# A change to a kernel

A Trainium2 kernel in Tile for eight cores. Each change is traced through the code before it is run; then its result is given, and at the end why.

## The inputs

From the reference program:

~~~python
kernel_name = 'mk_seq_preln_d1_jaxref_r8_d914cf'
_drawn_inputs = setup_float32
def setup_float32(seed: int=0):
    np.random.seed(seed)
    _w = jnp.asarray
    def _L0_attn_setup():
        import jax, jax.numpy as jnp
        import numpy as np
        N_HEADS = 16
        HEAD_DIM = 64
        DIM = 128
        BATCH = 2
        SEQ = 256
        key = jax.random.key(0)
        ks = jax.random.split(key, 6)
        hd = N_HEADS * HEAD_DIM
        scale_in = 1.0 / np.sqrt(DIM)
        scale_out = 1.0 / np.sqrt(hd)
        return {'x': jax.random.normal(ks[0], (BATCH, SEQ, DIM), dtype=jnp.float32), 'Wq': jax.random.normal(ks[1], (DIM, hd), dtype=jnp.float32) * scale_in, 'Wk': jax.random.normal(ks[2], (DIM, hd), dtype=jnp.float32) * scale_in, 'Wv': jax.random.normal(ks[3], (DIM, hd), dtype=jnp.float32) * scale_in, 'Wo': jax.random.normal(ks[4], (hd, DIM), dtype=jnp.float32) * scale_out, 'bo': jnp.zeros((DIM,), dtype=jnp.float32)}
    _L0_attn_in = _L0_attn_setup()
    def _L0_ffn_setup():
        import jax, jax.numpy as jnp
        import numpy as np
        NUM_EXPERTS = 160
        TOP_K = 8
        ROUTED_SCALE = 2.5
        HIDDEN = 128
        INTER = 64
        key = jax.random.key(0)
        ks = jax.random.split(key, 7)
        B, S = (1, 256)
        return {'hidden_states': jax.random.normal(ks[0], (B, S, HIDDEN), dtype=jnp.float32), 'router_w': jax.random.normal(ks[1], (NUM_EXPERTS, HIDDEN), dtype=jnp.float32) * 0.02, 'expert_bias': jnp.zeros((NUM_EXPERTS,), dtype=jnp.float32), 'w_gate': jax.random.normal(ks[2], (NUM_EXPERTS, INTER, HIDDEN), dtype=jnp.float32) * 0.02, 'w_down': jax.random.normal(ks[3], (NUM_EXPERTS, HIDDEN, INTER), dtype=jnp.float32) * 0.02, 'w_gate_shared': jax.random.normal(ks[4], (INTER, HIDDEN), dtype=jnp.float32) * 0.02, 'w_down_shared': jax.random.normal(ks[5], (HIDDEN, INTER), dtype=jnp.float32) * 0.02}
    _L0_ffn_in = _L0_ffn_setup()
    _d = {'L0_attn_x': _L0_attn_in['x'], 'L0_attn_Wq': _L0_attn_in['Wq'], 'L0_attn_Wk': _L0_attn_in['Wk'], 'L0_attn_Wv': _L0_attn_in['Wv'], 'L0_attn_Wo': _L0_attn_in['Wo'], 'L0_attn_bo': _L0_attn_in['bo'], 'L0_ffn_router_w': _L0_ffn_in['router_w'], 'L0_ffn_expert_bias': _L0_ffn_in['expert_bias'], 'L0_ffn_w_gate': _L0_ffn_in['w_gate'], 'L0_ffn_w_down': _L0_ffn_in['w_down'], 'L0_ffn_w_gate_shared': _L0_ffn_in['w_gate_shared'], 'L0_ffn_w_down_shared': _L0_ffn_in['w_down_shared']}
    _x0 = _d['L0_attn_x']
    _d['L0_attn_x'] = jax.random.normal(jax.random.fold_in(jax.random.key(0), 1), (16, 256, 128), dtype=_x0.dtype)
    del _x0
    return _d
def setup_float32(seed=0):
    import zlib
    import numpy as np
    out = dict(_drawn_inputs(seed))
    spreads = {'L0_attn_bo': (0.0, 0.1), 'L0_ffn_expert_bias': (0.0, 0.578)}
    factors = {'L0_ffn_router_w': 3.685,
     'L0_ffn_w_gate': 3.522,
     'L0_ffn_w_down': 3.508,
     'L0_ffn_w_gate_shared': 3.117,
     'L0_ffn_w_down_shared': 3.07}
    for name, (base, spread) in spreads.items():
        noise = np.random.default_rng([zlib.crc32(name.encode()), seed]).standard_normal(out[name].shape)
        drawn = base * np.exp(spread * noise) if base else spread * noise
        out[name] = jnp.asarray(drawn.astype(out[name].dtype))
    for name, factor in factors.items():
        out[name] = (out[name] * factor).astype(out[name].dtype)
    return out
def setup_inputs():
    return {k: jnp.asarray(v).astype(jnp.bfloat16) for k, v in setup_float32(0).items()}
~~~

## The kernel

This version passes the check below.

~~~python
import re
import concourse.bass as bass
from concourse import mybir
from concourse.masks import make_identity
BF = mybir.dt.bfloat16
F32 = mybir.dt.float32
ACTF = mybir.ActivationFunctionType
ALU = mybir.AluOpType
AX = mybir.AxisListType
ORDER = """
Ln1 xT0 xTc0 Lo1 k00 q02 k00e q00 q02e k03 q00e q03 Lm1 k03e k01 A0 q03e k01e q01 E0 v11 q01e v01 xT1 A3 v01e v11e v00 E3 xTc1 A1 v00e v10
k02 E1 v10e wg1 q11 wg1e A4 k02e k10 E4 q11e q10 v21 k10e A2 q10e wg0 v21e E2 k13 B3 k13e B0 wg0e A6 Na3 Na0 A12 Nb3 E6 q13 Nb0 B2 q13e wd0
E12 B1 Na2 wd0e B4 A5 Na1 Na4 Nb1 A11 E5 Nb2 k11 Nb4 v20 T0 k11e v20e wd1 E11 T0e q12 k12 q12e A7 A13 k12e E7 B6 O0 wd1e E13 Na6 B5 X0 v31
Nb6 A9 Na5 La0 v31e v30 A14 E9 v30e B7 sw Nb5 E14 B12 Na7 swc A8 Lb0 B13 Nb7 E8 R0 A15 Na12 Na13 Rc0 B11 Nb13 E15 L0 B8 Na11 Lg0 A10 Nb12 T1
Th0 Ka0 E10 G0 Na8 T1e Pb0 B10 U0 Nb11 O1 Nb8 Kb0 G1 X1 Na10 B9 La1 B15 C0 Na9 Nb10 U1 Nb9 G2 Na15 Lb1 B14 C0e U2 R1 G3 Nb15 T2 Na14 U3 Nb14
G4 Rc1 T2e L1 S11 S10 U4 G5 Lg1 T3 Ka1 Ss0 U5 G6 T3e O2 U6 M0 G7 X2 O3 U7 La2 G8 M1 S20 Ss1 D0 Th1 X3 U8 G9 M2 D1 gt0 M3 Pb1 D2 U9 Kb1 G10
Lb2 La3 R2 C1 U10 G11 C1e Rc2 D3 M4 U11 L2 S12 Lb3 G12 Lg2 M5 D4 Ss2 U12 R3 G13 Rc3 M6 L3 S21 D5 U13 Ka2 G14 M7 Th2 D6 U14 M8 G15 D7 Pb2 M9
U15 G16 Sx0 Lg3 D8 M10 U16 G17 Sx1 M11 D9 U17 S13 Kb2 G18 M12 Th3 C2 D10 Pb3 U18 G19 M13 D11 U19 C2e G20 M14 D12 gt1 U20 G21 M15 D13 U21 S22
G22 M16 gt2 D14 U22 Ka3 G23 gs2 D15 Ss3 U23 M17 G24 D16 M18 U24 G25 M19 D17 U25 Sx2 G26 FLa D18 M20 U26 G27 M21 D19 U27 G28 M22 D20 U28 Kb3
D21 M23 G29 M24 C3 G30 U29 C3e D22 U30 D23 M25 G31 M26 G32 U31 gs1 D24 D25 gt3 U32 M27 G33 gs3 D26 U33 M28 D27 F1 G34 M29 D28 U34 M30 G35
D29 M31 U35 D30 M32 G36 gs0 G37 U36 M33 D31 D32 U37 F2 M34 G38 M35 D33 U38 D34 M36 G39 M37 D35 U39 FLb S23 D36 M38 D37 M39 D38 Sx3 D39 FLc
F3 F0
"""
ENG = dict(p.split(":") for p in """
q00e:A k00e:A q01e:D k01e:A q02e:D k02e:A q03e:D k03e:A v00e:D v01e:D v10e:D v11e:A q10e:A k10e:D q11e:D k11e:D q12e:D k12e:D q13e:D k13e:D
v20e:A v21e:D v30e:D v31e:A wg0e:A wd0e:D wg1e:D wd1e:D T0e:D C0e:D T1e:D C1e:D T2e:D C2e:D T3e:D C3e:D
""".split())
SHIFT = 40.0
MESH = ("core_a", "core_b", "hbm")
def input_shard_spec():
    return {
        "L0_attn_x": (MESH, None, None),
        "L0_ffn_w_gate": (MESH, None, None),
        "L0_ffn_w_down": (MESH, None, None),
    }
def kernel(tc, ins, outs):
    nc = tc.nc
    x_in = ins["L0_attn_x"]
    out = outs[0]
    NT, NB, H, D, E, NP = 4, 2, 16, 64, 160, 8
    groups = [list(range(8))]
    from contextlib import ExitStack
    ctx = ExitStack()
    with ctx:
        const = ctx.enter_context(tc.tile_pool(name="const", bufs=1))
        work = ctx.enter_context(tc.tile_pool(name="work", bufs=4))
        pexp = ctx.enter_context(tc.tile_pool(name="pexp", bufs=5))
        cbp = ctx.enter_context(tc.tile_pool(name="cbp", bufs=12))
        moe = ctx.enter_context(tc.tile_pool(name="moe", bufs=3))
        dram = ctx.enter_context(tc.tile_pool(name="dram", bufs=1, space=bass.MemoryType.DRAM))
        ps2 = ctx.enter_context(tc.tile_pool(name="ps2", bufs=2, space=bass.MemoryType.PSUM))
        ps1 = ctx.enter_context(tc.tile_pool(name="ps1", bufs=4, space=bass.MemoryType.PSUM))
        eps = const.tile([128, 1], F32, name="eps")
        sq = const.tile([128, 1], F32, name="sq")
        nc.vector.memset(eps[:], 1e-5)
        nc.scalar.activation(sq[:], eps[:], ACTF.Sqrt)
        x_sb = const.tile([128, NT, 128], BF, name="x_sb")
        nc.sync.dma_start(out=x_sb[:, 0:2, :].rearrange("p t d -> p (t d)"), in_=x_in[0, :, :].rearrange("(p t) d -> p (t d)", t=2))
        nc.scalar.dma_start(out=x_sb[:, 2:4, :], in_=x_in[1, :, :].rearrange("(t p) d -> p t d", t=2))
        wq = const.tile([128, 1024], BF, name="wq")
        wk = const.tile([128, 1024], BF, name="wk")
        wv = const.tile([128, 1024], BF, name="wv")
        nc.scalar.dma_start(out=wq[:], in_=ins["L0_attn_Wq"][:, :])
        nc.sync.dma_start(out=wk[:], in_=ins["L0_attn_Wk"][:, :])
        nc.scalar.dma_start(out=wv[:], in_=ins["L0_attn_Wv"][:, :])
        wg_n = const.tile([128, 10, 128], BF, name="wg_n")
        nc.sync.dma_start(out=wg_n[:], in_=ins["L0_ffn_w_gate"][:, :, :].rearrange("e i h -> (e i) h").rearrange("(p f) h -> p f h", f=10))
        wd_n = const.tile([128, 20, 64], BF, name="wd_n")
        nc.sync.dma_start(out=wd_n[:], in_=ins["L0_ffn_w_down"][:, :, :].rearrange("e h i -> h e i"))
        bo_b = const.tile([128, 128], BF, name="bo_b")
        nc.sync.dma_start(out=bo_b[:], in_=ins["L0_attn_bo"][:].partition_broadcast(128))
        rw_a = const.tile([128, 128], BF, name="rw_a")
        rw_b = const.tile([128, 128], BF, name="rw_b")
        nc.sync.dma_start(out=rw_a[:], in_=ins["L0_ffn_router_w"][0:128, :])
        nc.gpsimd.memset(rw_b[:], 0.0)
        nc.sync.dma_start(out=rw_b[0:32, :], in_=ins["L0_ffn_router_w"][128:160, :])
        wo = const.tile([128, 8, 128], BF, name="wo")
        nc.sync.dma_start(out=wo[:], in_=ins["L0_attn_Wo"][:, :].rearrange("(k p) d -> p k d", p=128))
        wgs = const.tile([128, 128], BF, name="wgs")
        wds = const.tile([128, 128], BF, name="wds")
        nc.gpsimd.memset(wgs[64:128, :], 0.0)
        nc.gpsimd.memset(wds[:, 64:128], 0.0)
        nc.sync.dma_start(out=wgs[0:64, :], in_=ins["L0_ffn_w_gate_shared"][:, :])
        nc.sync.dma_start(out=wds[:, 0:64], in_=ins["L0_ffn_w_down_shared"][:, :])
        eb_b = const.tile([128, E], BF, name="eb_b")
        nc.sync.dma_start(out=eb_b[:], in_=ins["L0_ffn_expert_bias"][:].partition_broadcast(128))
        ident = const.tile([128, 128], BF, name="ident")
        make_identity(nc, ident[:])
        mhalf = const.tile([128, NT], F32, name="mhalf")
        warm = const.tile([128, 512], BF, name="warm")
        va = [[const.tile([128, 8, 65], BF, name=f"va{t}{h}") for h in range(2)] for t in range(NT)]
        xn = const.tile([128, NT, 128], BF, name="xn")
        xnT = [const.tile([128, 256], BF, name=f"xnT{b}") for b in range(NB)]
        wmine = [const.tile([128, 10, 128], BF, name=f"wmine{h}") for h in range(2)]
        wallg = const.tile([128, 8, 1280], BF, name="wallg")
        walld = const.tile([128, 8, 1280], BF, name="walld")
        qT = [[const.tile([128, 2, 256], BF, name=f"qT{b}{h}") for h in range(4)] for b in range(NB)]
        kT = [[const.tile([128, 2, 256], BF, name=f"kT{b}{h}") for h in range(4)] for b in range(NB)]
        xb = [const.tile([128, 128], F32, name=f"xb{g}") for g in range(NT)]
        smallT = const.tile([128, 4, 128], BF, name="smallT")
        x1 = [const.tile([128, 128], F32, name=f"x1{g}") for g in range(NT)]
        gs = [const.tile([128, 1], F32, name=f"gs{g}") for g in range(NT)]
        x2T = [const.tile([128, 128], BF, name=f"x2T{g}") for g in range(NT)]
        rcs = const.tile([128, NT, H], F32, name="rcs")
        ob = [const.tile([128, 2, 128], BF, name=f"ob{b}") for b in range(NB)]
        oall = [const.tile([128, 8, 256], BF, name="oall0")] + [const.tile([64, 8, 2, 128], BF, name=f"oall{i}") for i in (1, 2)]
        cw0 = const.tile([128, 208], BF, name="cw0")
        nc.gpsimd.memset(cw0[:, 160:208], 0.0)
        cdr = [dram.tile([E, 128], BF, name=f"cdr{g}") for g in range(1, NT)]
        cbq = []
        ones = const.tile([128, 128], BF, name="ones")
        good = const.tile([128, 2], BF, name="good")
        goods = const.tile([128, 8, 2], BF, name="goods")
        flag = const.tile([1, 1], mybir.dt.int32, name="flag")
        DQ = [nc.sync]
        st = {}
        def ln_stats(src, n, root=False):
            stt = work.tile([128, n, 6], F32, name="ln_st", tag="ln_st")
            for i in range(n):
                nc.vector.bn_stats(out=stt[:, i, :], in_=src[:, i, :])
            return ln_rest(stt, n, root)
        def ln_rest(stt, n, root=False):
            mv = work.tile([128, n, 2], F32, name="ln_mv", tag="ln_mv")
            for i in range(n):
                nc.vector.bn_aggr(out=mv[:, i, :], in_=stt[:, i, :])
            if root:
                sd = work.tile([128, n], F32, name="ln_sd", tag="ln_sd")
                nc.scalar.activation(sd[:], mv[:, :, 1], ACTF.Sqrt, bias=eps[:])
                return mv, sd
            ve = work.tile([128, n], F32, name="ln_ve", tag="ln_ve")
            nc.vector.tensor_scalar_add(ve[:], mv[:, :, 1], 1e-5)
            rs = work.tile([128, n], F32, name="ln_rs", tag="ln_rs")
            nc.gpsimd.tensor_tensor(out=rs[:], in0=ve[:], in1=mhalf[:, 0:n], op=ALU.pow)
            return mv, rs
        def ln_apply(src, dst, n, mv, rs, eng=nc.vector):
            for i in range(n):
                eng.tensor_scalar(
                    out=dst[:, i, :],
                    in0=src[:, i, :],
                    scalar1=mv[:, i, 0:1],
                    scalar2=rs[:, i : i + 1],
                    op0=ALU.subtract,
                    op1=ALU.mult,
                )
        def evac(n, dst, src):
            if ENG[n] == "A":
                nc.scalar.copy(dst, src)
            else:
                nc.vector.tensor_copy(dst, src)
        def Ln(b):
            stt = st["ln1"] = work.tile([128, 2, 6], F32, name="ln_st", tag="ln_st")
            for i in range(2):
                nc.vector.bn_stats(out=stt[:, i, :], in_=x_sb[:, 2 + i, :])
        def Lo(b):
            st["ln1"] = ln_rest(st["ln1"], 2)
        def Lm(b):
            ln_apply(x_sb[:, 2:4, :], xn[:, 2:4, :], 2, *st.pop("ln1"))
        def xT(b):
            pt = st["xT", b] = ps1.tile([128, 256], BF, name="pt", tag="one")
            for i in range(2):
                nc.tensor.transpose(pt[:, i * 128 : (i + 1) * 128], xn[:, 2 * b + i, :], ident[:])
        def xTc(b):
            nc.vector.tensor_copy(xnT[b][:], st.pop(("xT", b))[:])
        def q(b, u, w=wq, key="q"):
            ps = st[key, b, u] = ps1.tile([128, 2, 256], F32, name="qk", tag="one")
            for j in range(2):
                p = 2 * u + j
                nc.tensor.matmul(ps[:, j, :], lhsT=w[:, p * 128 : (p + 1) * 128], rhs=xnT[b][:], start=True, stop=True)
        def k(b, u):
            q(b, u, wk, "k")
        def qe(b, u):
            evac(f"q{b}{u}e", qT[b][u][:], st.pop(("q", b, u))[:])
        def ke(b, u):
            evac(f"k{b}{u}e", kT[b][u][:], st.pop(("k", b, u))[:])
        def v(t, h):
            ps = st["v", t, h] = ps1.tile([128, 512], F32, name="vv", tag="one")
            tt = t % 2 * 128
            nc.tensor.matmul(ps[:], lhsT=xnT[t // 2][:, tt : tt + 128], rhs=wv[:, h * 512 : (h + 1) * 512], start=True, stop=True)
        def ve(t, h):
            evac(f"v{t}{h}e", va[t][h][:, :, 0:64], st.pop(("v", t, h))[:].rearrange("p (h d) -> p h d", d=64))
        def wg(h):
            pw = st["wg", h] = ps1.tile([128, 5, 128], BF, name="pw", tag="one")
            for i in range(5):
                nc.tensor.transpose(pw[:, i, :], wg_n[:, 5 * h + i, :], ident[:])
        def wd(h):
            pw = st["wd", h] = ps1.tile([128, 5, 128], BF, name="pw", tag="one")
            for i in range(5):
                t = 5 * h + i
                nc.tensor.transpose(pw[:, i, :], wd_n[:, 2 * t : 2 * t + 2, :].rearrange("p a i -> p (a i)"), ident[:])
        def wge(h):
            view = wmine[0][:].rearrange("p k f -> p (k f)").rearrange("p (q f) -> p f q", f=10)
            evac(f"wg{h}e", view[:, 5 * h : 5 * h + 5, :], st.pop(("wg", h))[:])
            gather("g")
        def wde(h):
            evac(f"wd{h}e", wmine[1][:, 5 * h : 5 * h + 5, :], st.pop(("wd", h))[:])
            gather("d")
        def gather(which):
            st["n", which] = st.get(("n", which), 0) + 1
            for i, (w, dst) in enumerate((("g", wallg), ("d", walld))):
                if st.get(("n", w)) == 2 and (w == "g" or st.get(("n", "g")) == 3):
                    st["n", w] = 3
                    with tc.collective(replica_groups=groups, shared_outs=[dst[:]], sems=1) as cc:
                        (recv,) = cc.sems
                        inc = cc.remote_dma_broadcast_einops(
                            dst[:], wmine[i][:].rearrange("p k f -> p (k f)"), remote_sem=recv, repeat="R p f -> S p R f"
                        )
                        cc.wait_inc(recv, inc, acquire=[dst[:]])
        def sw():
            pr = st["sw"] = ps1.tile([128, 4, 128], BF, name="pr", tag="one")
            for i, w in enumerate((rw_a, rw_b, wgs, wds)):
                nc.tensor.transpose(pr[:, i, :], w[:], ident[:])
        def swc():
            pr = st.pop("sw")
            nc.vector.tensor_copy(smallT[:], pr[:])
        def A(n):
            g, u = divmod(n, 4)
            b, it = divmod(g, 2)
            ps = st["A", n] = ps2.tile([128, 2, 512], F32, name="s_ji", tag="two")
            for pp in range(2):
                for jt in range(2):
                    for o in range(2):
                        r = slice(64 * o, 64 * o + 64)
                        c0 = (2 * pp + jt) * 128
                        nc.tensor.matmul(
                            ps[:, o, c0 : c0 + 128],
                            lhsT=kT[b][u][r, pp, jt * 128 : jt * 128 + 128],
                            rhs=qT[b][u][r, pp, it * 128 : it * 128 + 128],
                            start=True,
                            stop=True,
                        )
        def E_(n):
            e = st["E", n] = pexp.tile([128, 2, 512], BF, name="pT", tag="pT")
            nc.scalar.activation(e[:], st.pop(("A", n))[:], ACTF.Exp, scale=0.125, bias=-SHIFT)
        def B(n):
            g, u = divmod(n, 4)
            b, it = divmod(g, 2)
            e = st.pop(("E", n))
            po = st["B", n] = ps1.tile([128, 4, 65], F32, name="po", tag="one")
            for c in range(4):
                pp, o = divmod(c, 2)
                h = 4 * u + c
                for jt in range(2):
                    c0 = (2 * pp + jt) * 128
                    nc.tensor.matmul(
                        po[:, c, :],
                        lhsT=e[:, o, c0 : c0 + 128],
                        rhs=va[2 * b + jt][h // 8][:, h % 8, :],
                        start=(jt == 0),
                        stop=(jt == 1),
                    )
        def Na(n):
            g, u = divmod(n, 4)
            nc.vector.reciprocal(rcs[:, g, 4 * u : 4 * u + 4].unsqueeze(2), st["B", n][:, :, 64:65])
        def Nb(n):
            g, u = divmod(n, 4)
            if ("at", g) not in st:
                st["at", g] = work.tile([128, 1024], BF, name="a_sb", tag="a_sb", bufs=4)
            nc.vector.tensor_tensor(
                out=st["at", g][:, u * 256 : (u + 1) * 256].rearrange("p (c d) -> p c d", d=64),
                in0=st.pop(("B", n))[:, :, 0:64],
                in1=rcs[:, g, 4 * u : 4 * u + 4].unsqueeze(2).to_broadcast([128, 4, 64]),
                op=ALU.mult,
            )
        def T(g):
            pa = st["T", g] = ps1.tile([128, 8, 128], BF, name="pa", tag="one")
            at = st.pop(("at", g))
            for i in range(8):
                nc.tensor.transpose(pa[:, i, :], at[:, i * 128 : (i + 1) * 128], ident[:])
        def Te(g):
            if "xb" not in st:
                st["xb"] = True
                for i in range(NT):
                    nc.gpsimd.tensor_tensor(out=xb[i][:], in0=x_sb[:, i, :], in1=bo_b[:], op=ALU.add)
            st["aT", g] = work.tile([128, 8, 128], BF, name="aT", tag="aT")
            evac(f"T{g}e", st["aT", g][:], st.pop(("T", g))[:])
        def O(g):
            aT = st.pop(("aT", g))
            pw_ = st["O", g] = ps1.tile([128, 128], F32, name="pwo", tag="one")
            for i in range(8):
                nc.tensor.matmul(pw_[:], lhsT=aT[:, i, :], rhs=wo[:, i, :], start=(i == 0), stop=(i == 7))
        def X(g):
            nc.vector.tensor_tensor(out=x1[g][:], in0=st.pop(("O", g))[:], in1=xb[g][:], op=ALU.add)
        def La(g):
            st["ln", g] = ln_stats(x1[g][:].unsqueeze(1), 1)
        def Lb(g):
            x2 = st["x2", g] = work.tile([128, 1, 128], BF, name="x2", tag="x2")
            ln_apply(x1[g][:].unsqueeze(1), x2, 1, *st.pop(("ln", g)))
        def R(g):
            pt = st["R", g] = ps1.tile([128, 128], BF, name="pt2", tag="one")
            nc.tensor.transpose(pt[:], st.pop(("x2", g))[:, 0, :], ident[:])
        def Rc(g):
            nc.vector.tensor_copy(x2T[g][:], st.pop(("R", g))[:])
        def L(g):
            pl = st["L", g] = ps1.tile([128, E], F32, name="pl", tag="one")
            nc.tensor.matmul(pl[:], lhsT=x2T[g][:], rhs=smallT[:].rearrange("p a f -> p (a f)")[:, 0:E], start=True, stop=True)
        def Lg(g):
            lg = st["lg", g] = work.tile([128, E], F32, name="lg", tag="lg")
            nc.vector.tensor_tensor(out=lg[:], in0=st.pop(("L", g))[:], in1=eb_b[:], op=ALU.add)
        def Th(g):
            th = st["th", g] = work.tile([128, E], F32, name="th", tag="th")
            nc.scalar.activation(th[:], st["lg", g][:], ACTF.Tanh, scale=0.5)
        def Pb(g):
            pb = st["pb", g] = work.tile([128, E], F32, name="pb", tag="pb")
            nc.scalar.activation(pb[:], st.pop(("th", g))[:], ACTF.Copy, scale=0.5, bias=0.5)
        def Ka(g):
            lg = st["lg", g]
            t8 = st["t8", g] = work.tile([128, 8], F32, name="t8", tag="t8")
            nc.vector.max(out=t8[:], in_=lg[:])
            rep = st["rep", g] = work.tile([128, E], F32, name="rep", tag="rep")
            nc.vector.match_replace(out=rep[:], in_to_replace=t8[:], in_values=lg[:], imm_value=-3.0e38)
        def Kb(g):
            rep, pb = st.pop(("rep", g)), st.pop(("pb", g))
            cw = st["cw", g] = cw0 if g == 0 else work.tile([128, E], BF, name="cw", tag="cw")
            if g == 0:
                view = cw[:, 0:160].rearrange("p (k q a) -> p a q k", a=2, q=10)
            else:
                view = cw[:].rearrange("p (q a k) -> p a q k", a=2, q=10)
            for a in range(2):
                nc.vector.scalar_tensor_tensor(
                    out=view[:, a, :, :],
                    in0=rep[:].rearrange("p (q k a) -> p q k a", k=8, a=2)[:, :, :, a],
                    scalar=-2.9e38,
                    in1=pb[:].rearrange("p (q k a) -> p q k a", k=8, a=2)[:, :, :, a],
                    op0=ALU.is_lt,
                    op1=ALU.mult,
                )
        def gt(g):
            t = st["gt", g] = work.tile([128, 8], F32, name="gtt", tag="gtt")
            nc.scalar.activation(t[:], st["t8", g][:], ACTF.Tanh, scale=0.5)
        def gs_(g):
            t = st.pop(("gt", g))
            nc.vector.tensor_scalar(out=t[:], in0=t[:], scalar1=0.5, scalar2=0.5, op0=ALU.mult, op1=ALU.add)
            nc.vector.tensor_reduce(out=gs[g][:], in_=t[:], op=ALU.add, axis=AX.X)
            nc.vector.tensor_scalar(out=gs[g][:], in0=gs[g][:], scalar1=1e-9, scalar2=0.4, op0=ALU.add, op1=ALU.mult)
            nc.vector.reciprocal(gs[g][:], gs[g][:])
        def C(g):
            cw = st.pop(("cw", g))
            if g == 0:
                pc = st["C", g] = ps1.tile([68, 8, 128], BF, name="pc", tag="one")
                for i in range(8):
                    nc.tensor.transpose(pc[:, i, :], cw[:, 20 * i : 20 * i + 68], ident[:])
            else:
                pc = st["C", g] = ps1.tile([80, 2, 128], BF, name="pc", tag="one")
                for i in range(2):
                    nc.tensor.transpose(pc[:, i, :], cw[:, 80 * i : 80 * i + 80], ident[:])
        def Ce(g):
            pc = st.pop(("C", g))
            if g == 0:
                crow = work.tile([20, 8, 128], BF, name="crow", tag="crow", bufs=1)
                evac(f"C{g}e", crow[:], pc[0:20, :, :])
                st["crow", g] = crow[:].rearrange("(q a) k t -> q a (k t)", a=2)
            else:
                c80 = work.tile([80, 2, 128], BF, name="c80", tag="c80")
                evac(f"C{g}e", c80[:], pc[:])
                DQ[-1].dma_start(out=cdr[g - 1][:].rearrange("(h r) t -> r h t", h=2), in_=c80[:])
                st["crow", g] = cdr[g - 1][:].rearrange("(q a k) t -> q a (k t)", a=2, k=8)
            spread()
        def spread():
            while len(cbq) < 40 and ("crow", len(cbq) // 10) in st and len(cbq) - pos["m"] < 12:
                crow, qq = st["crow", len(cbq) // 10], len(cbq) % 10
                cbt = cbp.tile([128, 8, 128], BF, name="cbt", tag="cbt")
                src = crow[qq].unsqueeze(1).to_broadcast([2, 64, 1024])
                DQ[-1].dma_start(out=cbt[:].rearrange("p k t -> p (k t)"), in_=src)
                cbq.append(cbt)
        def S1(g):
            z = st["S1", g] = ps1.tile([128, 128], F32, name="zs", tag="one")
            nc.tensor.matmul(z[:], lhsT=smallT[:, 2, :], rhs=x2T[g][:], start=True, stop=True)
        def Ss(g):
            s = st["ss", g] = moe.tile([128, 128], BF, name="ss", tag="ss", bufs=2)
            nc.scalar.activation(s[:], st.pop(("S1", g))[:], ACTF.Silu)
        def S2(g):
            ph = st["S2", g] = ps1.tile([128, 128], F32, name="ph", tag="one")
            nc.tensor.matmul(ph[:], lhsT=st.pop(("ss", g))[:], rhs=smallT[:, 3, :], start=True, stop=True)
        def Sx(g):
            nc.vector.tensor_tensor(out=x1[g][:], in0=st.pop(("S2", g))[:], in1=x1[g][:], op=ALU.add)
        def G(i):
            g, c = divmod(i, 10)
            z = st["z", i] = ps2.tile([128, 8, 128], F32, name="z", tag="two")
            for j in range(8):
                r, kk = divmod(8 * c + j, 10)
                nc.tensor.matmul(z[:, j, :], lhsT=wallg[:, r, kk * 128 : (kk + 1) * 128], rhs=x2T[g][:], start=True, stop=True)
        def U(i):
            s = st["s", i] = moe.tile([128, 8, 128], BF, name="s", tag="s", bufs=12)
            nc.scalar.activation(s[:], st.pop(("z", i))[:], ACTF.Silu)
        def M(i):
            hw = st["hw", i] = moe.tile([128, 8, 128], BF, name="hw", tag="hw")
            nc.vector.tensor_tensor(out=hw[:], in0=st.pop(("s", i))[:], in1=cbq[i][:], op=ALU.mult)
            pos["m"] = i + 1
            spread()
        def D_(i):
            g, c = divmod(i, 10)
            if c == 0:
                st["acc", g] = ps1.tile([128, 128], F32, name="acc", tag="one")
            hw = st.pop(("hw", i))
            for j in range(8):
                r, kk = divmod(8 * c + j, 10)
                nc.tensor.matmul(
                    st["acc", g][:],
                    lhsT=hw[:, j, :],
                    rhs=walld[:, r, kk * 128 : (kk + 1) * 128],
                    start=(c == 0 and j == 0),
                    stop=(c == 9 and j == 7),
                )
        def F(g):
            b, it = divmod(g, 2)
            nc.vector.scalar_tensor_tensor(
                out=ob[b][:, it, :], in0=st.pop(("acc", g))[:], scalar=gs[g][:], in1=x1[g][:], op0=ALU.mult, op1=ALU.add
            )
            if b == 0:
                st["half"] = st.get("half", 0) + 1
                if st["half"] % 2:
                    return
            if b == 0:
                src, dst, pat = ob[0][:].rearrange("p a f -> p (a f)"), oall[0], "R p f -> S p R f"
                to = out[:, :, :].rearrange("(r b) (p t) d -> b p r (t d)", b=2, t=2)[0]
            else:
                src, dst, pat = ob[1][:, it, :], oall[g - 1], "R (p t) f -> S p R t f"
                to = out[:, :, :].rearrange("(r b) (i p t) d -> b i p r (t d)", b=2, i=2, t=2)[1, it]
            frm = dst[:] if b == 0 else dst[:].rearrange("p r t f -> p r (t f)")
            with tc.collective(replica_groups=groups, shared_outs=[dst[:]], sems=1) as cc:
                (recv,) = cc.sems
                inc = cc.remote_dma_broadcast_einops(dst[:], src, remote_sem=recv, repeat=pat, **({} if b == 0 else {"sizes": {"t": 2}}))
                cc.wait_inc(recv, inc, acquire=[dst[:]])
            (DQ[-1] if g == 3 else nc.gpsimd).dma_start(out=to, in_=frm)
        def FLa():
            mm = work.tile([128, 2], F32, name="mm", tag="mm")
            flat = rcs[:].rearrange("p g h -> p (g h)")
            nc.vector.tensor_reduce(out=mm[:, 0:1], in_=flat, op=ALU.max, axis=AX.X)
            nc.vector.tensor_reduce(out=mm[:, 1:2], in_=flat, op=ALU.min, axis=AX.X)
            nc.vector.tensor_scalar(out=mm[:, 0:1], in0=mm[:, 0:1], scalar1=2.0**90, scalar2=None, op0=ALU.is_le)
            nc.vector.scalar_tensor_tensor(
                out=good[:, 0:1], in0=mm[:, 1:2], scalar=2.0**-100, in1=mm[:, 0:1], op0=ALU.is_ge, op1=ALU.mult
            )
            with tc.collective(replica_groups=groups, shared_outs=[goods[:]], sems=1) as cc:
                (recv,) = cc.sems
                inc = cc.remote_dma_broadcast_einops(goods[:], good[:], remote_sem=recv, repeat="R p f -> S p R f")
                cc.wait_inc(recv, inc, acquire=[goods[:]])
        def FLb():
            pf = st["FL"] = ps1.tile([128, 16], F32, name="pf", tag="one")
            nc.tensor.matmul(pf[:], lhsT=ones[:], rhs=goods[:].rearrange("p r f -> p (r f)"), start=True, stop=True)
        def FLc():
            cnt = work.tile([1, 1], F32, name="cnt", tag="cnt")
            nc.vector.tensor_reduce(out=cnt[:], in_=st.pop("FL")[0:1, :], op=ALU.add, axis=AX.X)
            nc.vector.tensor_scalar(out=flag[:], in0=cnt[:], scalar1=1023.5, scalar2=None, op0=ALU.is_lt)
        def safe_attention(g):
            b, it = divmod(g, 2)
            at = st["at", g] = work.tile([128, 1024], BF, name="a_sb", tag="a_sb", bufs=4)
            for p in range(8):
                ps = ps2.tile([128, 2, 512], F32, name="s_ij", tag="two")
                for o in range(2):
                    r = slice(64 * o, 64 * o + 64)
                    nc.tensor.matmul(
                        ps[:, o, 0:256],
                        lhsT=qT[b][p // 2][r, p % 2, it * 128 : it * 128 + 128],
                        rhs=kT[b][p // 2][r, p % 2, :],
                        start=True,
                        stop=True,
                    )
                mx = work.tile([128, 2], F32, name="mx", tag="mx")
                nc.vector.tensor_reduce(out=mx[:], in_=ps[:, :, 0:256], op=ALU.max, axis=AX.X)
                nc.vector.tensor_scalar_mul(mx[:], mx[:], -0.125)
                e = pexp.tile([128, 2, 512], BF, name="pT", tag="pT")
                for o in range(2):
                    nc.scalar.activation(e[:, o, 0:256], ps[:, o, 0:256], ACTF.Exp, scale=0.125, bias=mx[:, o : o + 1])
                pe = ps1.tile([128, 4, 128], BF, name="pe", tag="one")
                for o in range(2):
                    for jt in range(2):
                        nc.tensor.transpose(pe[:, 2 * o + jt, :], e[:, o, jt * 128 : jt * 128 + 128], ident[:])
                eT = pexp.tile([128, 2, 512], BF, name="pT", tag="pT")
                nc.vector.tensor_copy(eT[:, 0, :], pe[:].rearrange("p a t -> p (a t)"))
                po = ps1.tile([128, 2, 65], F32, name="po", tag="one")
                for o in range(2):
                    h = 2 * p + o
                    for jt in range(2):
                        c0 = (2 * o + jt) * 128
                        nc.tensor.matmul(
                            po[:, o, :],
                            lhsT=eT[:, 0, c0 : c0 + 128],
                            rhs=va[2 * b + jt][h // 8][:, h % 8, :],
                            start=(jt == 0),
                            stop=(jt == 1),
                        )
                rc = work.tile([128, 2, 1], F32, name="rc", tag="rc")
                nc.vector.reciprocal(rc[:], po[:, :, 64:65])
                nc.vector.tensor_tensor(
                    out=at[:, p * 128 : (p + 1) * 128].rearrange("p (c d) -> p c d", d=64),
                    in0=po[:, :, 0:64],
                    in1=rc[:].to_broadcast([128, 2, 64]),
                    op=ALU.mult,
                )
        def redo():
            for key in [kk for kk in st if isinstance(kk, tuple) and kk[0] == "crow"]:
                st.pop(key)
            cbq.clear()
            DQ.append(nc.gpsimd)
            pos["m"] = 0
            for g in range(NT):
                safe_attention(g)
                for name in "T Te O X La Lb R Rc L Lg Th Pb Ka Kb C Ce S1 Ss S2 Sx gt gs".split():
                    stage[name](g)
                for i in range(10 * g, 10 * g + 10):
                    for name in "GUMD":
                        stage[name](i)
                F(g)
        pos = {"m": 0}
        stage = {
            "xT": xT, "xTc": xTc, "q": q, "k": k, "v": v, "qe": qe, "ke": ke, "ve": ve, "wg": wg, "wd": wd, "wge": wge, "wde": wde,
            "sw": sw, "swc": swc, "A": A, "E": E_, "B": B, "Na": Na, "Nb": Nb, "T": T, "Te": Te, "O": O, "X": X, "La": La, "Lb": Lb, "R": R,
            "Rc": Rc, "L": L, "Lg": Lg, "Th": Th, "Pb": Pb, "Ka": Ka, "Kb": Kb, "gt": gt, "gs": gs_, "C": C, "Ce": Ce, "S1": S1,
            "Ss": Ss, "S2": S2, "Sx": Sx, "G": G, "U": U, "M": M, "D": D_, "F": F,
        }
        stage |= {"Ln": Ln, "Lo": Lo, "Lm": Lm, "FLa": FLa, "FLb": FLb, "FLc": FLc}
        def run(name):
            m = re.fullmatch(r"(S[12]|[A-Za-z]+)(\d*)(e?)", name)
            fn, num, tail = m.groups()
            args = [int(c) for c in num] if fn in ("q", "k", "v") else [int(num)] if num else []
            stage[fn + tail](*args)
        EN = mybir.EngineType
        with tc.manual_schedule(engines={EN.PE, EN.Activation, EN.DVE, EN.Pool}):
            V, S = nc.vector.tensor_copy, nc.scalar.copy
            nc.vector.memset(mhalf[:], -0.5)
            nc.vector.memset(ones[:], 1.0)
            nc.vector.memset(good[:], 0.0)
            nc.vector.memset(warm[:], 0.0)
            for t in range(NT):
                for h in range(2):
                    nc.vector.memset(va[t][h][:, :, 64:65], 1.0)
            pwarm = ps2.tile([128, 2, 512], F32, name="pwarm", tag="two")
            for i in range(7):
                nc.tensor.matmul(pwarm[:, 0, :], lhsT=warm[:, 0:128], rhs=warm[:], start=True, stop=True)
            mv, sd = ln_stats(x_sb[:, 0:2, :], 2, root=True)
            nc.scalar.activation(sq[:], eps[:], ACTF.Exp)
            nc.vector.reciprocal(sd[:], sd[:])
            ln_apply(x_sb[:, 0:2, :], xn[:, 0:2, :], 2, mv, sd)
            for name in ORDER.split():
                run(name)
            bad = nc.values_load(flag[0:1, 0:1], min_val=0, max_val=1)
            with tc.If(bad > 0):
                redo()
~~~

## The check

Each version is built for the chip and then run in the instruction-level simulator with its race detector on. The run must end, and the outputs must be finite and agree with the reference within bounds. A version can fail by a data race, a semaphore race, a deadlock, NaN or inf, wrong values, a read of memory that it has not written, or a refusal by the build. The simulator fills memory that was never written with NaN and refuses most reads of bytes that still belong to an earlier tile. Tile gives a tile its slot at its first write; tiles of one tag take their slots in the order in which the code first writes them, while other ready work may be reordered; a deadlock over slots is found when the kernel is built.

## Change 1, to the kernel above

~~~diff
--- before.py
+++ after.py
@@ -8,22 +8,22 @@
 ALU = mybir.AluOpType
 AX = mybir.AxisListType
 ORDER = """
-Ln1 xT0 xTc0 Lo1 k00 q02 k00e q00 q02e k03 q00e q03 Lm1 k03e k01 A0 q03e k01e q01 E0 v11 q01e v01 xT1 A3 v01e v11e v00 E3 xTc1 A1 v00e v10
-k02 E1 v10e wg1 q11 wg1e A4 k02e k10 E4 q11e q10 v21 k10e A2 q10e wg0 v21e E2 k13 B3 k13e B0 wg0e A6 Na3 Na0 A12 Nb3 E6 q13 Nb0 B2 q13e wd0
-E12 B1 Na2 wd0e B4 A5 Na1 Na4 Nb1 A11 E5 Nb2 k11 Nb4 v20 T0 k11e v20e wd1 E11 T0e q12 k12 q12e A7 A13 k12e E7 B6 O0 wd1e E13 Na6 B5 X0 v31
-Nb6 A9 Na5 La0 v31e v30 A14 E9 v30e B7 sw Nb5 E14 B12 Na7 swc A8 Lb0 B13 Nb7 E8 R0 A15 Na12 Na13 Rc0 B11 Nb13 E15 L0 B8 Na11 Lg0 A10 Nb12 T1
-Th0 Ka0 E10 G0 Na8 T1e Pb0 B10 U0 Nb11 O1 Nb8 Kb0 G1 X1 Na10 B9 La1 B15 C0 Na9 Nb10 U1 Nb9 G2 Na15 Lb1 B14 C0e U2 R1 G3 Nb15 T2 Na14 U3 Nb14
-G4 Rc1 T2e L1 S11 S10 U4 G5 Lg1 T3 Ka1 Ss0 U5 G6 T3e O2 U6 M0 G7 X2 O3 U7 La2 G8 M1 S20 Ss1 D0 Th1 X3 U8 G9 M2 D1 gt0 M3 Pb1 D2 U9 Kb1 G10
-Lb2 La3 R2 C1 U10 G11 C1e Rc2 D3 M4 U11 L2 S12 Lb3 G12 Lg2 M5 D4 Ss2 U12 R3 G13 Rc3 M6 L3 S21 D5 U13 Ka2 G14 M7 Th2 D6 U14 M8 G15 D7 Pb2 M9
-U15 G16 Sx0 Lg3 D8 M10 U16 G17 Sx1 M11 D9 U17 S13 Kb2 G18 M12 Th3 C2 D10 Pb3 U18 G19 M13 D11 U19 C2e G20 M14 D12 gt1 U20 G21 M15 D13 U21 S22
-G22 M16 gt2 D14 U22 Ka3 G23 gs2 D15 Ss3 U23 M17 G24 D16 M18 U24 G25 M19 D17 U25 Sx2 G26 FLa D18 M20 U26 G27 M21 D19 U27 G28 M22 D20 U28 Kb3
-D21 M23 G29 M24 C3 G30 U29 C3e D22 U30 D23 M25 G31 M26 G32 U31 gs1 D24 D25 gt3 U32 M27 G33 gs3 D26 U33 M28 D27 F1 G34 M29 D28 U34 M30 G35
-D29 M31 U35 D30 M32 G36 gs0 G37 U36 M33 D31 D32 U37 F2 M34 G38 M35 D33 U38 D34 M36 G39 M37 D35 U39 FLb S23 D36 M38 D37 M39 D38 Sx3 D39 FLc
-F3 F0
+Ln1 xT0 xTc0 Lo1 k01 q00 k01e k00 q00e k03 k00e q03 k03e v00 q03e wg1 Lm1 v00e A0 wg1e k02 E0 wg0 q01 wg0e q02 k02e A7 q01e A3 q02e xT1 E7
+wd0 xTc1 v10 wd0e wd1 E3 v01 v10e k10 A2 wd1e v01e v11 k10e k13 E2 B0 v11e q13 A1 Na0 k13e q13e A6 E1 q11 Nb0 B2 q11e B3 E6 q10 A15 Na2 Na3
+Nb2 B1 Nb3 E15 B7 q10e A5 k11 Na7 E5 Na1 A4 Nb1 v20 Nb7 E4 T0 v20e q12 A8 T0e k11e A11 E8 q12e k12 B5 k12e O0 E11 v30 Na5 Nb5 B6 A9 X0 v30e
+B4 La0 E9 A14 Na6 Na4 B8 Nb6 E14 v21 Nb4 v31 Na8 Lb0 sw Nb8 A12 v31e swc A10 E12 v21e B9 R0 T1 Na9 Rc0 Nb9 E10 L0 B12 Lg0 B11 T1e A13 Th0
+B10 Pb0 Na11 Na12 E13 Ka0 G0 O1 Na10 Nb11 U0 Nb12 G1 X1 Kb0 B15 Nb10 B14 C0 Na15 La1 B13 Na14 Nb15 U1 G2 Na13 Nb14 T2 Lb1 U2 C0e R1 G3 Rc1
+Nb13 S10 L1 G4 U3 T2e T3 Lg1 U4 S11 G5 T3e O2 U5 G6 X2 M0 O3 Th1 Ss1 U6 La2 G7 D0 M1 U7 G8 Ka1 D1 Pb1 M2 U8 G9 Lb2 X3 D2 Kb1 U9 M3 G10 R2 C1
+U10 D3 Rc2 C1e M4 L2 S12 G11 gt1 Ss0 M5 D4 U11 G12 M6 D5 U12 La3 G13 Lg2 M7 D6 U13 G14 Lb3 M8 R3 Th2 D7 U14 Ka2 G15 M9 D8 U15 G16 M10 D9 Pb2
+Ss2 M11 U16 G17 Rc3 Kb2 D10 M12 U17 G18 M13 S21 D11 gt2 U18 G19 M14 D12 U19 C2 G20 C2e M15 D13 U20 G21 M16 D14 U21 FLa L3 G22 Lg3 D15 M17
+U22 G23 Sx1 M18 D16 Th3 U23 gs2 S20 G24 Ka3 D17 Pb3 gt0 U24 M19 G25 D18 M20 gt3 U25 G26 M21 D19 U26 Sx0 D20 M22 G27 Kb3 G28 gs0 U27 C3 D21
+M23 C3e D22 U28 M24 G29 M25 D23 U29 D24 F0 M26 FLb G30 gs1 G31 U30 M27 D25 D26 F1 U31 gs3 S22 G32 M28 G33 U32 D27 M29 D28 U33 G34 M30 D29
+U34 FLc G35 Sx2 M31 D30 U35 M32 G36 D31 M33 U36 G37 M34 D32 U37 F2 G38 M35 D33 U38 D34 M36 G39 M37 D35 U39 S13 D36 M38 Ss3 D37 M39 S23 D38
+Sx3 D39 F3
 """
 ENG = dict(p.split(":") for p in """
-q00e:A k00e:A q01e:D k01e:A q02e:D k02e:A q03e:D k03e:A v00e:D v01e:D v10e:D v11e:A q10e:A k10e:D q11e:D k11e:D q12e:D k12e:D q13e:D k13e:D
-v20e:A v21e:D v30e:D v31e:A wg0e:A wd0e:D wg1e:D wd1e:D T0e:D C0e:D T1e:D C1e:D T2e:D C2e:D T3e:D C3e:D
+q00e:D k00e:A q01e:A k01e:A q02e:D k02e:A q03e:A k03e:D v00e:A v01e:A v10e:D v11e:D q10e:D k10e:D q11e:D k11e:A q12e:D k12e:D q13e:D k13e:A
+v20e:D v21e:D v30e:A v31e:A wg0e:D wd0e:D wg1e:D wd1e:D T0e:D C0e:D T1e:D C1e:D T2e:D C2e:D T3e:D C3e:A
 """.split())
 SHIFT = 40.0
 MESH = ("core_a", "core_b", "hbm")
@@ -366,7 +366,7 @@
             z = st["S1", g] = ps1.tile([128, 128], F32, name="zs", tag="one")
             nc.tensor.matmul(z[:], lhsT=smallT[:, 2, :], rhs=x2T[g][:], start=True, stop=True)
         def Ss(g):
-            s = st["ss", g] = moe.tile([128, 128], BF, name="ss", tag="ss", bufs=2)
+            s = st["ss", g] = moe.tile([128, 128], BF, name="ss", tag="ss", bufs=4)
             nc.scalar.activation(s[:], st.pop(("S1", g))[:], ACTF.Silu)
         def S2(g):
             ph = st["S2", g] = ps1.tile([128, 128], F32, name="ph", tag="one")
@@ -421,7 +421,7 @@
                 (recv,) = cc.sems
                 inc = cc.remote_dma_broadcast_einops(dst[:], src, remote_sem=recv, repeat=pat, **({} if b == 0 else {"sizes": {"t": 2}}))
                 cc.wait_inc(recv, inc, acquire=[dst[:]])
-            (DQ[-1] if g == 3 else nc.gpsimd).dma_start(out=to, in_=frm)
+            (DQ[-1] if len(cbq) == 40 else nc.gpsimd).dma_start(out=to, in_=frm)
         def FLa():
             mm = work.tile([128, 2], F32, name="mm", tag="mm")
             flat = rcs[:].rearrange("p g h -> p (g h)")
~~~

### Trace

1. Hunks. (a) `ORDER`: the emission order of every stage on PE, Activation, DVE and Pool. It touches tag `one` (4 one-bank slots), tag `two` (2 two-bank slots), `pT` (5), `s` (12), `hw` (3), `cbt` (12), `ss`, and the order of the collectives. (b) `ENG`: which of ACT and DVE evacuates each PSUM tile. (c) `ss` goes from `bufs=2` to `bufs=4`. (d) The output DMA of `F` picks its queue by `len(cbq) == 40` instead of `g == 3`.

2. Is any stage lost or run before its input? All q and k (00-03, 10-13), v (00 to 31), E0-E15, B0-B15 and G/U/M/D 0-39 appear. A0 follows q00e and k00e. A7 and A3 follow q03e and k03e; A2 follows k02e and q02e; A1 follows q01e. A15 and A11 follow k13e and q13e, A8 follows q10e and k10e, A9 follows q11e and k11e, A14 follows k12e. B0 reads `va[0][0]` and `va[1][0]`: v00e and v10e come earlier. B2 needs v01e and v11e: earlier. B8 needs v20e and v30e: earlier. B11 needs v21e and v31e: both precede B9. T0 follows Nb0, Nb2, Nb3, Nb1; T1 follows Nb7, Nb5, Nb6, Nb4; T2 follows Nb11 and Nb10; T3 follows Nb13. Inputs precede their uses.

3. Router chain. Lm1 precedes xT1, and xTc1 precedes k10. Rc1 precedes S11, L1 and G10; Rc2 precedes L2, S12 and G20; Rc3 (after G17) precedes L3, G30 and S13. Kb1 follows Ka1 and Pb1; Kb2 follows Ka2 and Pb2; Kb3 follows Ka3 and Pb3, and C3 comes after it. gs0, gs1, gs2 and gs3 each follow their gt and precede F0, F1, F2 and F3. Sx0 precedes F0, Sx1 F1, Sx2 F2, Sx3 F3. Each `Sx` overwrites `x1[g]` only after La and Lb read it. FLa follows the last Na (Na13). Every read has its writer.

4. Could tag `one` need a fifth slot? Live sets by hand:
   - Opening: k01, q00; k00; k03; q03, v00; wg1. After wg0 and q01: k02, wg0, q01 = 3. After v01: v10, wd1, v01 = 3, then k10 in place of v10.
   - Middle: at `sw`: B8, v21, v31, sw = 4; Nb6 and Nb4 stand before it. Nb8 then frees one. At O1: B12, B11, B10, O1 = 4; Nb11 follows, Nb12, X1. At B13: B15, B14, C0, B13 = 4; the next allocator, T2, comes after Nb15 and Nb14, leaving C0, B13, T2. R1 follows C0e, so 3.
   - acc0 opens at D0 with S10 and O3. At C1: S10, acc0, R2, C1 = 4; Rc2 and C1e free two; L2 and S12 give 4 again; Ss0 and Lg2 free two before R3.
   - acc0 survives to F0. At C2: acc0, acc1, S21, C2 = 4; C2e precedes L3, which makes 4; Lg3 and Sx1 free two. S20 makes 3 and Sx0 precedes D20. C3: acc0, acc1, acc2, C3 = 4; C3e, then F0 frees acc0. FLb: 3. After F1: acc2, FLb, then S22 = 3. FLc and Sx2 precede D30. S13 and S23 come one at a time with acc3.
   The maximum is 4, with each release emitted before the fifth claim, so no slot cycle arises here.

5. Tag `two`. A7 and A3 are live after E0; A1 and A6 after E2; A8 and A11 after E5 and E4; A12 and A10 after E14. E13 precedes G0. G3 and G4 are both live after U2, and G5 follows U3 and U4. G27 and G28 are live after U26; G30 and G31 after U29; G32 and G33 after U31. Two at most.

6. `pT`, five slots, written by E and released by B. At E11: 6, 15, 4, 8, 11 = 5, B5 having gone first. At E12: 15, 11, 9, 14, 12 = 5; B9 precedes E10, which makes 5 again; B12, B11 and B10 precede E13. It fits with no spare.

7. `hw`, three slots. M4 and M5 stand after D3: 2, and D4 precedes M6. After M13: 11, 12, 13 = 3, D10 being earlier; D11 then M14 = 3; D12 then M15; D13 then M16. After M25: 23, 24, 25; after M27: 25, 26, 27, since D23 and D24 precede M26. M35 holds 33, 34, 35; M37 holds 35, 36, 37 after D33 and D34. Each D follows its M. `s`: U5 precedes M0, so six or so live of 12.

8. `cbt`: does M read `cbq[i]` that does not exist? M10 follows C1e (between D3 and M4), M20 follows C2e, M30 follows C3e. At C1e m=4, so len grows 10 to 16. At C3e m=24 and len goes 30 to 36. The guard `len(cbq) - pos["m"] < 12` keeps twelve live, the releasing M already emitted.

9. `ss`: Ss1, Ss0 and Ss2 are all written before S21: three live. Two slots would have stuck; four hold them. S20 and S22 follow, then Ss3 and S23. The added bytes: 2 × 256 = 512 per partition.

10. Space, with 32-byte padding and the printed tiles: const 110880; work 34560; pexp 10240; cbp 24576; moe 24576 + 6144 + 1024 = 31744. Total 212000. The SBUF page of the Trainium skill gives 224 − 16 KiB ≈ 208 KiB, or 212992. 992 bytes are left, tight but inside, before any unprinted allocation of the builder.

11. `ENG`: all evacuations have an entry. "A" means `nc.scalar.copy` from PSUM to an SBUF bf16 tile, which ScalarE may read and write. v00e:A writes stride-65 runs, and the ones column at 64 is written by a separate memset. C3e:A reads bf16 transposes: legal.

12. `F`. F0 sets half=1 and returns; F1 sets 2 and broadcasts `ob[0]` after both halves are written. In `redo`, F0 makes 3 and returns, F1 makes 4 and sends. Queue: M27 sets m=28 before F1, so `spread` reaches 28+12=40 and F1, F2 and F3 all use `nc.sync`. No spread DMA remains to queue behind their receive waits. In `redo` both branches are gpsimd. `to` and `frm` are unchanged, and the DMA reads `oall`, acquired by `cc.wait_inc(recv, inc, acquire=[dst[:]])`.

13. Collective order: g (at wg0e), d (at wd1e), FLa, F1, F2, F3, identical on all cores. `gather` fires g first because wg0e is second of its pair; wd1e then brings d to 2 with g at 3. FLb reads `goods` after its acquire; FLc writes `flag` before `values_load`.

14. Weighing: no missing producer, no fifth slot, no illegal operand. The riskiest new accesses are the three-live `ss` tiles, closed by `bufs=4`, and the F1 output DMA on sync, closed by len 40 at M27. Leftover doubt sits on the 992 bytes and on full-slot moments in `one` and `pT`. The forecast is a pass.

Verdict before the run: it passes the check (chance of passing: 88 in 100).

### Result

The version passed the check.

## Why change 1 passed

A near version deadlocked:

~~~text
concourse.bass_interp.DeadlockException: Deadlock detected!
Tile ss_1299 (needed by I-1300, InstActivation from kernel.py::370) is waiting for a slot of tag 'ss' (without tag= or offset=, a tile's tag is its name) of pool 'moe' (bufs=2); all of that tag's slots are held by ss_1007, ss_1154.
Tile z_1331 (needed by I-1332, InstMatmult from kernel.py::381) is waiting for a slot of tag 'two' of pool 'ps2' (bufs=2); all of that tag's slots are held by z_1278, z_1305.
[cut]
~~~

From that version to this one:

~~~diff
--- before.py
+++ after.py
@@ -367,5 +367,5 @@
             nc.tensor.matmul(z[:], lhsT=smallT[:, 2, :], rhs=x2T[g][:], start=True, stop=True)
         def Ss(g):
-            s = st["ss", g] = moe.tile([128, 128], BF, name="ss", tag="ss", bufs=2)
+            s = st["ss", g] = moe.tile([128, 128], BF, name="ss", tag="ss", bufs=4)
             nc.scalar.activation(s[:], st.pop(("S1", g))[:], ACTF.Silu)
         def S2(g):
@@ -422,5 +422,5 @@
                 inc = cc.remote_dma_broadcast_einops(dst[:], src, remote_sem=recv, repeat=pat, **({} if b == 0 else {"sizes": {"t": 2}}))
                 cc.wait_inc(recv, inc, acquire=[dst[:]])
-            (DQ[-1] if g == 3 else nc.gpsimd).dma_start(out=to, in_=frm)
+            (DQ[-1] if len(cbq) == 40 else nc.gpsimd).dma_start(out=to, in_=frm)
         def FLa():
             mm = work.tile([128, 2], F32, name="mm", tag="mm")
~~~

The place that decides it is tag `ss`. The new `ORDER` writes `Ss1`, `Ss0` and `Ss2` before the first reader, `S21`; three tiles are therefore live, and `bufs=4` holds them.

The near version had `bufs=2`. Its message says `ss_1299` waits while `ss_1007` and `ss_1154` hold the slots: by the order this is `Ss2` waiting on `Ss1` and `Ss0`, since no other three `ss` tiles are live together. Activation is then stopped at `Ss2`, ahead of `U16`. On PE, `S21`, which would release `Ss1`'s tile, stands after `G18`. `z_1331` (`G18`, the second `z` tile emitted after `Ss2`) needs a slot of tag `two`, held by `z_1278` and `z_1305` (`G16` and `G17`, emitted just before and just after `Ss2`), and `G16`'s slot is freed only by `U16`. That closes a ring: `Ss2`, `S21`, `G18`, `U16`.

The rule is in the code and the message: a slot is freed when the tile's last access (for `ss`, its reader) has finished, and the manual schedule keeps the emitted order of each engine it lists. In the starting kernel, `bufs=2` sufficed because `S20` read `Ss0`'s tile before `Ss1`, only `Ss1` and `Ss2` were live when `S21` came, and `S22` stood before `Ss3`.

The `len(cbq) == 40` edit has no part in the printed ring. The deadlock was found at build, so the near version gave no program.

On a chip. No chip run of this version is shown, and a pass in the simulator leaves that open.

The trace in hindsight. The forecast was right. Step 9 decided it: "three live. Two slots would have stuck; four hold them", which the near version's message bears out. Recounted: tag `one` peaks at 4, `pT` at 5, `hw` at 3, and the space total is 212000 of about 212,800 bytes, about 800 left. The pass settles step 14's doubts about those bytes and the full slots for this build. Step 10 left builder allocations that are not printed out of its sum. Step 9 stated the missing slot but not the PE and Activation ring that makes it fatal. Step 12's queue choice is sound; whether the older choice alone would fail is not run.

To carry over. When a hand-written engine order is rearranged, recount each tag's live tiles between writer and last reader, and check whether that reader stands behind work needing the stalled engine.
